# A change to a kernel

A Trainium2 kernel in raw Bass. Each change is traced through the code before it is run; then its result is given, and at the end why.

## The inputs

From the reference program:

~~~python
kernel_name = 'mk_hybrid_d1_jaxref_r8_807b40'
~~~

The reference program's inputs, by name, type and shape:

~~~text
L0_attn_a_x: float32 [2, 2048, 128]
L0_attn_a_w_qkv: float32 [128, 3072]
L0_attn_a_w_conv: float32 [16, 1, 13, 1]
L0_attn_a_w_fc: float32 [1024, 128]
L0_attn_a_b_fc: float32 [128]
L0_attn_b_W_attn: float32 [128, 384]
L0_attn_b_b_attn: float32 [384]
L0_attn_b_W_proj: float32 [128, 128]
L0_attn_b_b_proj: float32 [128]
L0_ffn_w_gate: float32 [352, 128]
L0_ffn_w_up: float32 [352, 128]
L0_ffn_w_down: float32 [128, 352]
~~~

## The kernel

This version passes the check below. Parts that the changes do not touch are left out, as marked.

~~~python
from contextlib import ExitStack
import concourse.bass as bass
from concourse import mybir
F32 = mybir.dt.float32
BF16 = mybir.dt.bfloat16
ALU = mybir.AluOpType
ACT = mybir.ActivationFunctionType
AX = mybir.AxisListType.X
P = 128
B, N = 2, 2048
NT = N // P
TILES = B * NT
H, DH, M = 16, 64, 32
SEG = N // M
# ... lines 15 to 23 left out
HG = 4
U = HG * B
CH = H * DH // P
# ... lines 27 to 29 left out
F = 352
NWT = 6 * P + F
FK = (P, P, F - 2 * P)
BLK = 16
PN = TILES // 2
QN = TILES // 4
FILL = 4
HB, D = 16, 8
QD = 4
# ... lines 39 to 41 left out
VW = D + HR * D
RND = 4194304.0
# ... lines 44 to 49 stand in the diff
LIN_FILL = {27: -4, 28: -3, 29: -2, 30: -1}
TIE = 1.0 - 2.0 ** -23
SQ = (RND / 6.0) ** 0.5
def build(nc, x_d, wqkvT_d, band_d, wfc_d, bfc_d, wattn_d, battn_d, wproj_d, bproj_d,
          wg_d, wu_d, wd_d, eye_d, scaled_eye_d, tri_d, blockmask_d, headones_d, rowhead_d, valid_d, centre_d, out_d):
    with ExitStack() as ctx:
# ... lines 56 to 62 left out
        def need(eng, name, value):
            if not (isinstance(value, int) and value <= 0):
                eng.wait_ge(s[name], value)
        X = sb("X", [P, TILES, P])
        eye_store = sb("eye", [P, P + 2])
        eye = eye_store[:, 0:P]
# ... lines 69 to 80 left out
        a_bd, aT_bd, wqkvT = (arena[:, k:k + n].rearrange("p (u c) -> p u c", c=P) for k, n in
# ... lines 82 to 87 left out
        hT = [xnt[:, (8 + 6 * k) * P:(14 + 6 * k) * P].rearrange("p (k c n) -> p k c n", k=2, c=3) for k in range(2)]
# ... lines 89 to 91 left out
        qkM, kqM = (t[:, :].rearrange("p (h c) -> p h c", h=H) for t in (qbd1, wqkv))
# ... lines 93 to 97 left out
        G1_store = sb("G1", [P, B * HM])
        G1 = G1_store[:, :].rearrange("p (b n) -> p b n", b=B)
# ... lines 100 to 102 left out
        Mh = early1[:, 0:H * P].rearrange("p (h n) -> p h n", h=H)
        G3 = early1[:, H * P:].rearrange("p (b n) -> p b n", b=B)
        blk_store = sb("blk", [P, 3 * NWT // BLK])
        a2s = sb("a2s", [P, 5, U])
        small = sb("small", [P, 4])
# ... lines 108 to 127 left out
        wn, wq = S1[:, 0:NWT], A1[:, 0:NWT]
        kv, prod = late[:, 0:NWT], late[:, NWT:2 * NWT]
        wguT = sb("wguT", [P, 2 * F])
        wdT = sb("wdT", [P, 3, P])
        xoff = sb("xoff", [P, QD * P], BF16)
        hoff_store = sb("hoff", [P, 4 * F], BF16)
        hoff = [hoff_store[:, 2 * k * F:2 * (k + 1) * F] for k in range(2)]
        offset = hoff_store[:, 0:NWT]
        blk = blk_store[:, :].rearrange("p (k n) -> p k n", k=3)
        xblk = sb("xblk", [P, 3, QD * P // BLK])
        hblk = [sb("hblk0", [P, 3, 2 * F // BLK]), sb("hblk1", [P, 3, 2 * F // BLK])]
# ... lines 139 to 159 left out
        ps = ctx.enter_context(nc.psum_tensor("ps", [P, 8, 512], F32))
        psf = ps[:, :, :].rearrange("p a b -> p (a b)")
        def banks(k, n, width):
            return psf[:, k * 512:(k + n) * 512].rearrange("p (u n) -> p u n", n=width)
# ... lines 164 to 178 left out
        def ffn_pairs(p, n):
            return p * PN + n
        def ffn_quads(p, n):
            return p * QN + n
# ... lines 183 to 244 left out
        def _(g):
# ... lines 246 to 299 left out
                layernorm_moments(0, q)
            g.wait_ge(s["band_loaded"], 16 * 2)
# ... lines 302 to 307 stand in the diff
               op=ALU.mult).then_inc(s["w_quant"], 1)
            g.wait_ge(s["mh_done"], 2)
# ... lines 310 to 316 left out
            def bfc_add(q):
                tt(out=X[:, q * QD:(q + 1) * QD, :], in0=X[:, q * QD:(q + 1) * QD, :],
                   in1=bfc[:, :].unsqueeze(1).broadcast_to([P, QD, P]), op=ALU.add).then_inc(s["bfc_added"], 1)
            g.wait_ge(s["wT_done"], 1)
# ... lines 321 to 328 left out
            def lin_bias(q):
                g.wait_ge(s["lin_xb_done"], q + 1)
                tt(out=X[:, q * QD:(q + 1) * QD, :], in0=X[:, q * QD:(q + 1) * QD, :],
                   in1=bproj[:, :].unsqueeze(1).broadcast_to([P, QD, P]), op=ALU.add).then_inc(s["lin_bias_added"], 1)
# ... lines 333 to 345 left out
            for n in range(TILES):
                if n % QD == 0 and n > 0:
                    layernorm_moments(1, n // QD - 1)
                if n in ATT_FILL:
                    step0(ATT_FILL[n])
# ... lines 351 to 359 stand in the diff
                    lin_cap(0, ek, "lin_ek_done", "lin_ek_capped")
                if r == 16:
# ... lines 362 to 367 left out
            for n in range(TILES):
                q, phase = (n + 1) // QD + 1, (n + 1) % QD
# ... lines 370 to 387 left out
        def _(a):
# ... lines 389 to 397 left out
            def xnT_copy(q):
                b, t = divmod(q * QD, NT)
                a.wait_ge(s["xnT_done"], q + 1)
                act(xl[:, b, t // 2 * 4:t // 2 * 4 + 2 * QD].rearrange("p (t k) -> p t k", k=2), quad_banks(q)[:, :, P:P + 2],
                    ACT.Copy).then_inc(s["xl_copied"], 1)
                act(XNT[:, b, HALO + t * P:HALO + (t + QD) * P].rearrange("p (k c) -> p k c", c=P), quad_banks(q)[:, :, 0:P],
                    ACT.Copy).then_inc(s["xnT_copied"], 1)
            def product_copy(t, g):
                a.wait_ge(s["pairs_done"], g + 1)
                act(t[:, g % 4 * 4:g % 4 * 4 + 4, :], banks(pair_bank(g), 1, P), ACT.Copy).then_inc(s["pairs_copied_act"], 1)
            def g_copy(t, k, bank):
                a.wait_ge(s["g_done"], k + 1)
                act(t[:, :, k % 2 * HM // 2:(k % 2 + 1) * HM // 2].rearrange("p b (h m) -> p b h m", m=M),
                    ps[:, bank, :].rearrange("p (h b m) -> p b h m", b=B, m=M), ACT.Copy,
                    scale=DH ** -0.5 / SEG).then_inc(s["g_copied"], 1)
            for q in range(QN):
                normalise_tiles(q)
                if q > 0:
# ... lines 416 to 448 stand in the diff
            def att1_copy(w):
# ... lines 450 to 461 stand in the diff
                    newton_y(i + 1, 0)
                att1_exp(2 * i + 1)
# ... lines 464 to 472 left out
            def att3_copies(n):
                for k in (1, 3):
                    a.wait_ge(s["p3T_done"], 4 * n + k + 1)
                    act(P3T[:, 4 * k:4 * k + 4, :], banks(5, 1, P), ACT.Copy).then_inc(s["p3T_copied_act"], 1)
            def att3_value(n):
                a.wait_ge(s["av_done"], n + 1)
                a.wait_ge(s["s3_recip"], n + 1)
                act(y3[:, unit(n)[2], :], ps[:, 6, 0:P], ACT.Copy, scale=m3[:, 2, n % B:n % B + 1]).then_inc(s["y3_done"], 1)
            def w3_copy(b, k):
                a.wait_ge(s["w3_done"], 3 * b + k + 1)
                act(of_batch((y3T, Fv, W3)[k], b), banks(W3_BANKS[b][k], 1, P), ACT.Copy).then_inc(s["w3_copied"], 1)
# ... lines 484 to 508 left out
            def ffn(p):
# ... lines 510 to 528 left out
                def hT_copy(r):
                    n = ffn_pairs(p, r)
                    need(a, "f_down", n - 1)
                    for k in range(2):
                        a.wait_ge(s["fh_T"], 2 * n + k + 1)
                        act(hT[r % 2][:, k, :, :], ps[:, T_BANK + k, 0:3 * P].rearrange("p (c n) -> p c n", c=3),
                            ACT.Copy).then_inc(s["fh_T_copied"], 1)
                def down_copy(r):
                    n = ffn_pairs(p, r)
                    a.wait_ge(s["f_down"], n + 1)
                    act(X[:, 2 * r:2 * r + 2, :], ps[:, T_BANK + 1, 0:2 * P].rearrange("p (k c) -> p k c", k=2), ACT.Copy).then_inc(s["f_x_done"], 1)
                def offset_x(q):
# ... lines 541 to 543 left out
                    act(xoff[:, :], ps[:, X_BANK, :], ACT.Square, scale=SQ).then_inc(s["fx_offset"], 1)
                    a.wait_ge(s["fx_offset"], 2 * n + 1)
                    act(xoff[:, :], xoff[:, :], ACT.Identity, bias=lnc[:, 3:4]).then_inc(s["fx_offset"], 1)
                def offset_h(r):
                    n = ffn_pairs(p, r)
                    a.wait_ge(s["fh_ratio"], n + 1)
                    need(a, "fh_grid", n - 1)
                    act(hoff[r % 2][:, :].rearrange("p (k n) -> p k n", k=2), up_banks(r), ACT.Square, scale=SQ).then_inc(s["fh_offset"], 1)
                    a.wait_ge(s["fh_offset"], 2 * n + 1)
                    act(hoff[r % 2][:, :], hoff[r % 2][:, :], ACT.Identity, bias=lnc[:, 3:4]).then_inc(s["fh_offset"], 1)
                def last_square(k):
                    a.wait_ge(s["fh_ratio"], ffn_pairs(p, PN) + k)
                    act(hoff[1][:, k * F:(k + 1) * F], up_banks(PN - 1)[:, k, :], ACT.Square, scale=SQ).then_inc(s["fh_offset"], 1)
                def last_offset(k):
                    a.wait_ge(s["fh_offset"], 2 * ffn_pairs(p, PN - 1) + 2 * k + 1)
                    act(hoff[1][:, k * F:(k + 1) * F], hoff[1][:, k * F:(k + 1) * F], ACT.Identity,
                        bias=lnc[:, 3:4]).then_inc(s["fh_offset"], 1)
                def last_turn_copy(k):
                    n = ffn_pairs(p, PN - 1)
                    need(a, "f_down", n - 1)
                    a.wait_ge(s["fh_T"], 2 * n + k + 1)
                    act(hT[1][:, k, :, :], ps[:, LAST_T[k], 0:3 * P].rearrange("p (c n) -> p c n", c=3), ACT.Copy).then_inc(s["fh_T_copied"], 1)
                def last_copy(k):
                    a.wait_ge(s["f_down"], ffn_pairs(p, PN) + k)
                    act(X[:, TILES - 2 + k, :], ps[:, LAST_OUT[k], 0:P], ACT.Copy).then_inc(s["f_x_done"], 1)
# ... lines 569 to 584 left out
                def step(r):
                    q = (r + FILL) // 2
                    if p == 1 and r >= PN - 1:
                        last_step(r)
# ... lines 589 to 596 stand in the diff
                        xT_copy(q - 1)
                    if r % 2 == 0 and q < QN:
                        offset_x(q)
                    if r % 2 and q + 1 < QN:
# ... lines 601 to 608 stand in the diff
            (step0, normalise0), (step1, normalise1) = ffn(0), ffn(1)
            def lin_norm(q):
                a.wait_ge(s["moment_step"], 2 * TILES + (q + 1) * QD)
                need(a, "lin_xT_done", q)
                for k in range(QD):
                    t = q * QD + k
                    last = act(xb[:, k, :], X[:, t, :], ACT.Identity, scale=rstd[:, t:t + 1], bias=shift[:, t:t + 1])
                last.then_inc(s["lin_xb_done"], 1)
            def lin_xbT(q):
                a.wait_ge(s["lin_xT_done"], q + 1)
                need(a, "lin_v_done", q)
                act(xbT, ps[:, turn_bank(q), :], ACT.Copy).then_inc(s["lin_xbT_copied"], 1)
            def lin_exp_q(q):
                a.wait_ge(s["lin_q_done"], q + 1)
                need(a, "lin_phq_done", q)
                act(eq, ps[:, FRONT_B, :], ACT.Exp, bias=bias_qk[:, 0:1]).then_inc(s["lin_eq_done"], 1)
            def lin_exp_k(q):
                a.wait_ge(s["lin_k_done"], q + 1)
                need(a, "lin_phk_done", q)
                act(ek, ps[:, FRONT_A, :], ACT.Exp, bias=bias_qk[:, 1:2]).then_inc(s["lin_ek_done"], 1)
            def lin_pk(q):
                a.wait_ge(s["lin_pkT_done"], q + 1)
                need(a, "lin_state_added", lin_states((q - 1) * QD))
                act(pk[q % 2], ps[:, FRONT_A, :].rearrange("p (k c) -> p k c", c=P), ACT.Copy).then_inc(s["lin_pk_copied"], 1)
            def lin_spread(q):
                a.wait_ge(s["lin_rden_done"], q + 1)
                need(a, "lin_rdenT_done", q)
                act(rdenB.rearrange("p (k h i) -> p k h i", k=QD, i=D), rden.unsqueeze(3).broadcast_to([P, QD, HB, D]),
                    ACT.Copy).then_inc(s["lin_rden_spread"], 1)
            def lin_raw(n):
                a.wait_ge(s["lin_s23_done"], n + 1)
                need(a, "lin_masked_pool", n)
                act(raw.rearrange("p (a n) -> p a n", a=2), ps[:, SCORE_BANK + 2:SCORE_BANK + 4, :], ACT.Copy).then_inc(s["lin_raw_copied"], 1)
            def lin_yT(n):
                a.wait_ge(s["lin_num_done"], n + 1)
                need(a, "lin_proj_done", n - 1)
                act(ynT[n % 2], ps[:, NUM_BANK, 0:P], ACT.Copy).then_inc(s["lin_yT_copied"], 1)
# ... lines 646 to 649 left out
            for r in range(PN + 3):
                step0(r)
                if r == 11:
# ... lines 653 to 667 stand in the diff
                if n + 1 < TILES:
                    lin_raw(n + 1)
                if q < TILES // QD:
                    if phase == 0:
# ... lines 672 to 684 left out
                if n == 26:
                    a.wait_ge(s["lin_qn_done"], QN)
# ... lines 687 to 692 left out
        def _(v):
            tt, ts, stt = nc.vector.tensor_tensor, nc.vector.tensor_scalar, nc.vector.scalar_tensor_tensor
            reduce, copy, recip = nc.vector.tensor_reduce, nc.vector.tensor_copy, nc.vector.reciprocal
# ... lines 696 to 704 left out
            def product_copy(t, g):
                v.wait_ge(s["pairs_done"], g + 1)
                copy(out=t[:, g % 4 * 4:g % 4 * 4 + 4, :], in_=banks(pair_bank(g), 1, P)).then_inc(s["pairs_copied_dve"], 1)
# ... lines 708 to 721 left out
            reduce(out=blk[:, 0, :], in_=by_block(wn), axis=AX, op=ALU.max, apply_absolute_value=True).then_inc(s["w_chain"], 1)
# ... lines 723 to 728 left out
            stt(out=by_block(kv), in0=by_block(wn), scalar=TIE, in1=blk[:, 1, :].unsqueeze(2).broadcast_to([P, NWT // BLK, BLK]),
                op0=ALU.mult, op1=ALU.mult).then_inc(s["w_chain"], 1)
            product_copy(qkM, 4)
            v.wait_ge(s["w_abs"], 1)
# ... lines 733 to 739 stand in the diff
            v.wait_ge(s["a2_chain"], 1)
            tt(out=a2[:, :, :], in0=scores2, in1=a2s[:, 0, :].unsqueeze(2).broadcast_to([P, U, M]),
               op=ALU.subtract).then_inc(s["a2_shifted"], 1)
            v.wait_ge(s["a2_exp"], 1)
            reduce(out=a2s[:, 1, :], in_=a2[:, :, :], axis=AX, op=ALU.add).then_inc(s["a2_chain"], 1)
            v.wait_ge(s["a2_chain"], 2)
            recip(out=a2s[:, 2, :], in_=a2s[:, 1, :]).then_inc(s["a2_chain"], 1)
            v.wait_ge(s["a2_chain"], 3)
            v.wait_ge(s["filled"], 1)
            for c in range(4):
                k = slice(32 * c, 32 * c + 32)
                last = tt(out=a_bd[k, :, 32 * c:32 * c + 32], in0=a2[k, :, :], in1=a2s[k, 2, :].unsqueeze(2).broadcast_to([32, U, M]),
                          op=ALU.mult)
            last.then_inc(s["abd_done"], 1)
# ... lines 754 to 763 stand in the diff
            reduce(out=row[:, 0:2], in_=ps[0:1, 2, 0:2 * P].rearrange("p (k n) -> p k n", n=P), axis=AX,
                   op=ALU.max).then_inc(s["a2_chain"], 1)
# ... lines 766 to 770 left out
            copy(out=small[:, 2:3], in_=ps[:, 2, 2 * P:2 * P + 1]).then_inc(s["norm_copied"], 1)
            v.wait_ge(s["norm_copied"], 1)
            ts(out=zT[:, :, :], in0=a_bd, scalar1=small[:, 2:3], scalar2=None, op0=ALU.mult).then_inc(s["z0_done"], 1)
# ... lines 774 to 778 left out
            def att1_shift(w):
                scores = att1_heads(ps[0:WI, score_bank(w), :])
                v.wait_ge(s["s1_done"], w + 1)
                reduce(out=att1_row(0, w), in_=scores, axis=AX, op=ALU.max).then_inc(s["s1_max"], 1)
                v.wait_ge(s["s1_max"], w + 1)
                need(v, "a1_done", w - NW + 1)
                tt(out=att1_heads(S1v[:, w % NW, :]), in0=scores, in1=att1_row(0, w).unsqueeze(2).broadcast_to([WI, H, M]),
                   op=ALU.subtract).then_inc(s["s1_shifted"], 1)
            def att1_sum(w):
                v.wait_ge(s["s1_exp"], w + 1)
                reduce(out=att1_row(1, w), in_=att1_heads(S1v[:, w % NW, :]), axis=AX, op=ALU.add).then_inc(s["s1_sum"], 1)
# ... lines 790 to 794 left out
                    ts(out=att1_row(3, w), in0=att1_row(2, w), scalar1=valid[:, w % WN:w % WN + 1], scalar2=None,
                       op0=ALU.mult).then_inc(s["s1_scale"], 1)
# ... lines 797 to 802 stand in the diff
                for hf in range(2):
                    v.wait_ge(s[done], 2 * i + hf + 1)
                    tt(out=t1[:, 4 * hf:4 * hf + 4, :], in0=kI[:, stage, :].unsqueeze(1).broadcast_to([P, 4, P]),
                       in1=banks(4 + hf, 1, P), op=ALU.subtract).then_inc(s[f"poly{stage}"], 1)
            def newton_zT(i):
                for hf in range(2):
                    v.wait_ge(s["zT_done"], 2 * i + hf + 1)
# ... lines 810 to 823 stand in the diff
                reduce(out=m3[:, 0, n % B:n % B + 1], in_=psf[:, 0:N], axis=AX, op=ALU.max, negate=True).then_inc(s["s3_max"], 1)
# ... lines 825 to 844 left out
            def att_out(n):
                v.wait_ge(s["att_out_done"], n + 1)
                tt(out=X[:, n, :], in0=ps[:, OUT_BANK + n % 2, 0:P], in1=X[:, n, :], op=ALU.add).then_inc(s["att_x_done"], 1)
            def ffn(p):
# ... lines 849 to 852 left out
                def scale(name, b, largest, n, free):
# ... lines 854 to 883 left out
                def gated(r):
# ... lines 885 to 887 left out
                    tt(out=up_banks(r), in0=up_banks(r), in1=pair(xnt[:, k:k + 2 * F]), op=ALU.mult).then_inc(s["f_h"], 1)
                def absmax_h(r):
                    v.wait_ge(s["f_h"], ffn_pairs(p, r + 1))
# ... lines 891 to 898 left out
                def move_h(r):
# ... lines 900 to 902 left out
                    tt(out=pair(hmoved[r % 2]), in0=up_banks(r), in1=pair(hoff[r % 2][:, :]), op=ALU.add).then_inc(s["fh_moved"], 1)
                last = up_banks(PN - 1)
                last_blocks = last.rearrange("p k (b j) -> p k b j", j=BLK)
                last_largest = up_banks(PN - 1, F, F // BLK)
# ... lines 907 to 913 stand in the diff
                    tt(out=last[:, k, :], in0=last[:, k, :], in1=sil[2 + k], op=ALU.mult).then_inc(s["f_h"], 1)
                    v.wait_ge(s["f_h"], ffn_pairs(p, PN) + k)
                    reduce(out=last_largest[:, k, :], in_=last_blocks[:, k, :, :], axis=AX, op=ALU.max,
                           apply_absolute_value=True).then_inc(s["fh_absmax"], 1)
# ... lines 918 to 924 stand in the diff
                    recip(out=last_blk(1, k), in_=last_blk(2, k)).then_inc(s["fh_inverse"], 1)
                    v.wait_ge(s["fh_inverse"], n)
                    stt(out=last_blocks[:, k, :, :], in0=last_blocks[:, k, :, :], scalar=TIE,
                        in1=last_blk(1, k).unsqueeze(2).broadcast_to([P, F // BLK, BLK]), op0=ALU.mult,
                        op1=ALU.mult).then_inc(s["fh_ratio"], 1)
                def last_move(k):
                    v.wait_ge(s["fh_offset"], 2 * ffn_pairs(p, PN - 1) + 2 * k + 2)
                    need(v, "fh_grid", ffn_pairs(p, PN - 2))
                    tt(out=last_of(hmoved[1], k), in0=last[:, k, :], in1=last_of(hoff[1], k), op=ALU.add).then_inc(s["fh_moved"], 1)
                def last_quantise(k):
                    v.wait_ge(s["fh_moved"], ffn_pairs(p, PN) + 2 * k)
                    tt(out=last_of(hmoved[1], k), in0=last_of(hmoved[1], k), in1=last_of(hoff[1], k),
                       op=ALU.subtract).then_inc(s["fh_moved"], 1)
                    v.wait_ge(s["fh_moved"], ffn_pairs(p, PN) + 2 * k + 1)
                    need(v, "fh_T", 2 * ffn_pairs(p, PN - 2))
                    tt(out=hquant[1][:, k, :].rearrange("p (b j) -> p b j", j=BLK), in0=last_of(hmoved[1], k).rearrange("p (b j) -> p b j", j=BLK),
                       in1=last_blk(2, k).unsqueeze(2).broadcast_to([P, F // BLK, BLK]), op=ALU.mult).then_inc(s["last_quant"], 1)
# ... lines 942 to 986 left out
            step0, step1 = ffn(0), ffn(1)
# ... lines 988 to 996 left out
            def lin_scan(q):
                v.wait_ge(s["lin_phk_done"], q + 1)
                need(v, "lin_qk_done", q - 1)
                fresh = q % (NT // QD) == 0
                if not fresh:
                    v.wait_ge(s["lin_kcum_done"], q)
                nc.vector.tensor_tensor_scan(out=kcum[q % 2], data0=one[:, 0:1].broadcast_to([P, QW]), data1=phk[q % 2],
                                             initial=0.0 if fresh else kcum[1 - q % 2][:, QW - 1:QW], op0=ALU.mult,
                                             op1=ALU.add).then_inc(s["lin_kcum_done"], 1)
# ... lines 1006 to 1013 left out
            def lin_den(q):
                v.wait_ge(s["lin_den_done"], q + 1)
                ts(out=den, in0=ps[:, FRONT_B, 0:QD * HB].rearrange("p (k h) -> p k h", h=HB), scalar1=1e-6, scalar2=None,
                   op0=ALU.add).then_inc(s["lin_den_copied"], 1)
                v.wait_ge(s["lin_den_copied"], q + 1)
                need(v, "lin_rden_spread", q)
                recip(out=rden, in_=den).then_inc(s["lin_rden_done"], 1)
# ... lines 1021 to 1024 left out
            def lin_qbd(q):
                v.wait_ge(s["lin_qn_done"], q + 1)
                for h in range(HR):
                    last = ts(out=qbd[q % 2][:, h, :], in0=qn[q % 2], scalar1=rowhead[:, h:h + 1], scalar2=None, op0=ALU.mult)
                last.then_inc(s["lin_qbd_done"], 1)
            def lin_mask(n):
                v.wait_ge(s["lin_s01_done"], n + 1)
                need(v, "lin_num_done", n - 1)
                tt(out=masked[n % 2][:, 0:8, :], in0=psf[:, SCORE_BANK * QW:(SCORE_BANK + 2) * QW].rearrange("p (h t) -> p h t", t=P),
                   in1=tri[:, :].unsqueeze(1).broadcast_to([P, 8, P]), op=ALU.mult).then_inc(s["lin_masked_dve"], 1)
# ... lines 1035 to 1038 left out
            def lin_out(n):
                v.wait_ge(s["lin_proj_done"], n + 1)
                v.wait_ge(s["lin_bias_added"], n // QD + 1)
                tt(out=X[:, n, :], in0=ps[:, NUM_BANK, 0:P], in1=X[:, n, :], op=ALU.add).then_inc(s["lin_x_done"], 1)
# ... lines 1043 to 1045 left out
            for n in range(TILES):
# ... lines 1047 to 1051 left out
                if n in ATT_FILL:
                    step0(ATT_FILL[n])
# ... lines 1054 to 1062 stand in the diff
                    v.wait_ge(s["vbd_zeroed"], 2)
                    ts(out=bias_qk[:, 2:4], in0=bias_qk[:, 0:2], scalar1=1.0, scalar2=None, op0=ALU.add).then_inc(s["lin_bias_qk"], 1)
# ... lines 1065 to 1076 stand in the diff
                    lin_out(n - 1)
                if q < TILES // QD and phase == 3:
# ... lines 1079 to 1088 stand in the diff
                    lin_scan(q)
                    if n > 0:
                        lin_v(q)
                if q < TILES // QD and phase == 2:
# ... lines 1093 to 1104 left out
        def _(pe):
            mm, tp = nc.tensor.matmul, nc.tensor.transpose
# ... lines 1107 to 1137 left out
            pe.wait_ge(s["xnT_copied"], QN - 1)
            pe.wait_ge(s["xl_copied"], QN)
            landmark_products(kqM, 0, 0)
            pe.wait_ge(s["pairs_copied_dve"], 4)
            landmark_products(kqM, 1, 1)
            pair_products(1, 1)
            pe.wait_ge(s["xnT_copied"], QN)
            pe.wait_ge(s["g_copied"], 2)
            for b in range(B):
                for c in range(4):
                    last = mm(banks(2, 1, M)[32 * c:32 * c + 32, 0:U, :].rearrange("p (g b) m -> p g b m", b=B)[:, :, b, :], xl[:, b, :],
                              G1[:, b, :].rearrange("p (g c m) -> p g c m", c=4, m=M)[:, :, c, :], start=True, stop=True)
            last.then_inc(s["sim2_done"], 1)
# ... lines 1151 to 1175 stand in the diff
                              start=True, stop=True)
                last.then_inc(s[name], 1)
            def att1_scores(w):
                b = w // WN
                need(pe, "s1_shifted", w)
                mm(ps[0:WI, score_bank(w), :], XNT[:, b, w % WN * WO:w % WN * WO + WI], G1[:, b, :], start=True,
                   stop=True).then_inc(s["s1_done"], 1)
            def att1_conv(w):
                pe.wait_ge(s["a1_done"], w + 1)
                need(pe, "conv_copied", w if w < LEAD - 2 else w - 1)
                for g in range(HG):
                    for c in range(4):
                        h = 4 * g + c
                        last = mm(ps[32 * c:32 * c + 32, conv_bank(w), g * WO:(g + 1) * WO], A1v[:, w % NW, h * M:(h + 1) * M],
# ... lines 1190 to 1201 stand in the diff
            def newton_zT(i):
                for hf in range(2):
                    pe.wait_ge(s["poly2"], 2 * i + hf + 1)
                    need(pe, "zT_copied", 2 * i - 1 + hf)
                    if i == 0:
# ... lines 1207 to 1231 stand in the diff
                att1_scores(2 * i + 1)
                if i + 1 < ITERS:
# ... lines 1234 to 1312 left out
            def ffn(p):
                def x_transposes(q, r):
                    n = ffn_quads(p, q)
                    pe.wait_ge(s["fx_quant"], n + 1)
# ... lines 1317 to 1320 left out
                def gate(t):
                    n = ffn_tiles(p, t)
                    pe.wait_ge(s["fx_T_copied"], ffn_quads(p, t // QD + 1))
                    need(pe, "f_silu", n)
                    mm(ps[:, GATE_BANK, 0:F], xT[t // QD % 2][:, t % QD, :], wguT[:, 0:F], start=True, stop=True).then_inc(s["f_gate"], 1)
                def up(t):
                    r = t // 2
                    need(pe, "fh_moved", ffn_pairs(p, max(r - 1, 0)))
                    mm(up_banks(r)[:, t % 2, :], xT[t // QD % 2][:, t % QD, :], wguT[:, F:2 * F], start=True, stop=True).then_inc(s["f_up"], 1)
                def h_transposes(r):
                    n = ffn_pairs(p, r)
                    pe.wait_ge(s["fh_quant"], n + 1)
                    need(pe, "fx_T_copied", ffn_quads(p, min((r + 5) // 2, QN)))
                    need(pe, "fh_T_copied", 2 * n)
                    for k in range(2):
                        if k == 1:
                            need(pe, "f_x_done", n)
# ... lines 1338 to 1352 stand in the diff
                        last = tp(ps[0:FK[c], LAST_T[k], c * P:(c + 1) * P], hquant[1][:, k, c * P:c * P + FK[c]], eye[:, :])
                    last.then_inc(s["fh_T"], 1)
                def last_down(k):
                    pe.wait_ge(s["fh_T_copied"], 2 * ffn_pairs(p, PN - 1) + k + 1)
                    for c in range(3):
                        last = mm(ps[:, LAST_OUT[k], 0:P], hT[1][0:FK[c], k, c, :], wdT[0:FK[c], c, :], start=(c == 0), stop=False)
                    last = mm(ps[:, LAST_OUT[k], 0:P], eye[:, :], X[:, TILES - 2 + k, :], start=False, stop=True)
                    last.then_inc(s["f_down"], 1)
# ... lines 1361 to 1369 stand in the diff
                        return
                    if 0 <= r + 1 < PN:
                        gate(2 * r + 3)
                    if r % 2 == 0 and 0 < q <= QN:
# ... lines 1374 to 1376 left out
                        up(2 * r + 3)
                    if 0 <= r - 2 < PN:
# ... lines 1379 to 1384 stand in the diff
            step0, step1 = ffn(0), ffn(1)
            def lin_transposes(q):
                pe.wait_ge(s["lin_xb_done"], q + 1)
                need(pe, "lin_den_copied" if q == 1 else "lin_qn_done", q)
                for k in range(QD):
                    last = tp(ps[:, turn_bank(q), k * P:(k + 1) * P], xb[:, k, :], eye[:, :])
                last.then_inc(s["lin_xT_done"], 1)
            def lin_q_mm(q):
                pe.wait_ge(s["lin_xbT_copied"], q + 1)
                need(pe, "lin_den_copied", q)
                mm(ps[:, FRONT_B, :], wattn[:, 0:P], xbT, start=True, stop=True).then_inc(s["lin_q_done"], 1)
            def lin_k_mm(q):
                need(pe, "lin_qn_done", q)
                mm(ps[:, FRONT_A, :], wattn[:, P:2 * P], xbT, start=True, stop=True).then_inc(s["lin_k_done"], 1)
# ... lines 1399 to 1407 left out
            def lin_den_mms(q):
                pe.wait_ge(s["lin_qk_done"], q + 1)
                pe.wait_ge(s["lin_v_copied"], q + 1)
                for k in range(QD):
                    last = mm(ps[:, FRONT_B, k * HB:(k + 1) * HB], qk[:, k * P:(k + 1) * P], headones[:, :], start=True, stop=True)
                last.then_inc(s["lin_den_done"], 1)
            def lin_rdenT(q):
                pe.wait_ge(s["lin_rden_spread"], q + 1)
                pe.wait_ge(s["lin_pk_copied"], q + 1)
                for k in range(QD):
                    last = tp(ps[:, FRONT_A, k * P:(k + 1) * P], rdenB[:, k * P:(k + 1) * P], eye[:, :])
                last.then_inc(s["lin_rdenT_done"], 1)
            def lin_scores(n):
                q, k = divmod(n, QD)
                pe.wait_ge(s["lin_qbd_done"], q + 1)
                need(pe, "lin_masked_dve", n)
                for r in range(RG):
                    if r == 2:
                        need(pe, "lin_raw_copied", n)
                    last = mm(ps[:, SCORE_BANK + r, :].rearrange("p (h t) -> p h t", t=P), phk[q % 2][32 * r:32 * r + 32, k * P:(k + 1) * P],
                              qbd[q % 2][32 * r:32 * r + 32, :, k * P:(k + 1) * P], start=True, stop=True)
                    if r == 1:
                        last.then_inc(s["lin_s01_done"], 1)
                last.then_inc(s["lin_s23_done"], 1)
# ... lines 1432 to 1453 left out
            def lin_proj(n):
                pe.wait_ge(s["lin_yT_copied"], n + 1)
                mm(ps[:, NUM_BANK, 0:P], ynT[n % 2], wproj[:, :], start=True, stop=True).then_inc(s["lin_proj_done"], 1)
            for n in range(TILES):
# ... lines 1458 to 1464 left out
                if n in ATT_FILL:
                    step0(ATT_FILL[n])
            pe.wait_ge(s["b_loaded"], 16 * 8)
# ... lines 1468 to 1475 stand in the diff
                    lin_transposes(0)
                if r == 14:
                    pe.wait_ge(s["f_silu"], ffn_tiles(0, TILES))
                    lin_q_mm(0)
# ... lines 1480 to 1490 stand in the diff
                q, phase = (n + 1) // QD + 1, (n + 1) % QD
                front = q < TILES // QD
                if n + 1 < TILES:
                    lin_scores(n + 1)
# ... lines 1495 to 1521 left out
def kernel(**inputs):
# ... lines 1523 to 1532 left out
    eye = np.eye(P, dtype=np.float32)
# ... lines 1534 to 1556 left out
~~~

## The check

Each version is built for the chip and then run in the instruction-level simulator with its race detector on. The run must end, and the outputs must be finite and agree with the reference within bounds. A version can fail by a data race, a semaphore race, a deadlock, NaN or inf, wrong values, a read of memory that it has not written, or a refusal by the build. The simulator fills memory that was never written with NaN and refuses most reads of bytes that still belong to an earlier tile. The race detector takes semaphore waits and drains, with what follows from them, as order. Queue order serves between TensorE's matmuls and transposes, except in the row-tile case below; on another engine it does not order a compute instruction's write after an earlier compute instruction's read, whatever the distance. It also counts as data races, when nothing orders them, two engines on one PSUM bank and 32-partition quadrant, reads included; two matmuls from different row tiles of one tiling mode into one bank and quadrant; and two Pool instructions in which different Q7 cores both read or both write the same 16 partitions, the cores being counted from each operand's start partition. A wait on an engine's compute instruction covers its earlier compute instructions. Most reads of SBUF or PSUM bytes last written under another tensor's name are refused, padding included.

## Change 1, to the kernel above

~~~diff
--- before.py
+++ after.py
@@ -44,6 +44,7 @@
 RND_MIN = RND * (1.0 + 2.0 ** -7)
 GATE_BANK, X_BANK, T_BANK, OUT_BANK = 0, 7, 5, 5
 LAST_T, LAST_OUT = (0, 7), (1, 2)
+MH_BANKS = (6, 2)
 W3_BANKS = ((0, 1, 2), (3, 0, 1))
 FRONT_A, FRONT_B, SCORE_BANK, STATE_BANK, NUM_BANK = 7, 0, 1, 5, 6
 ATT_FILL = {13: -4, 19: -3, 25: -2, 31: -1}
@@ -302,6 +303,7 @@
             tt(out=band[:, :, :], in0=band[:, :, :], in1=centre[:, :].unsqueeze(1).broadcast_to([WI, H, WO]),
                op=ALU.add).then_inc(s["band_done"], 1)
             g.wait_ge(s["w_chain"], 6)
+            g.wait_ge(s["abd_done"], 1)
             tt(out=wn, in0=prod, in1=offset[:, :], op=ALU.subtract).then_inc(s["w_grid"], 1)
             g.wait_ge(s["w_grid"], 1)
             tt(out=blocks(wq), in0=blocks(wn), in1=blk[:, 2, :].unsqueeze(2).broadcast_to([P, NWT // BLK, BLK]),
@@ -351,9 +353,9 @@
             layernorm_moments(1, QN - 1)
             g.wait_ge(s["b_loaded"], 16 * 8)
             for r in range(PN + 3):
-                step0(r)
                 if r == 16:
                     lin_qk(0)
+                step0(r)
                 finish0(r)
                 if r == 15:
                     lin_cap(0, eq, "lin_eq_done", "lin_eq_capped")
@@ -416,33 +418,33 @@
                     xnT_copy(q - 1)
             xnT_copy(QN - 1)
             product_copy(qkM, 5)
+            g_copy(G1, 0, 0)
             a.wait_ge(s["w_chain"], 4)
             act(offset[:, 0:NWT], kv[:, 0:NWT], ACT.Abs, scale=RND).then_inc(s["w_abs"], 1)
-            g_copy(G1, 0, 0)
             g_copy(G1, 1, 1)
             product_copy(qkM, 7)
+            product_copy(qkM, 6)
             a.wait_ge(s["a2_shifted"], 1)
             act(a2[:, :, :], a2[:, :, :], ACT.Exp, scale=1.0 / SEG).then_inc(s["a2_exp"], 1)
             g_copy(G3, 2, 3)
             g_copy(G3, 3, 4)
             a.wait_ge(s["aT_done"], 1)
             act(aT_bd[:, 0:4, :], banks(0, 1, P), ACT.Copy).then_inc(s["aT_copied"], 1)
-            a.wait_ge(s["aT_summed"], 1)
+            a.wait_ge(s["aT_summed"], 2)
             act(aT_bd[:, 4:8, :], banks(1, 1, P), ACT.Copy).then_inc(s["aT_copied"], 1)
             def weights_copy():
                 a.wait_ge(s["wT_done"], 1)
-                act(wguT[:, :].rearrange("p (g n) -> p g n", g=2), ps[:, 5:7, 0:F], ACT.Copy)
-                act(wdT[:, 0:2, :], ps[:, 7, 0:2 * P].rearrange("p (c n) -> p c n", n=P), ACT.Copy)
-                act(wdT[0:FK[2], 2, :], ps[0:FK[2], 7, 2 * P:3 * P], ACT.Copy).then_inc(s["wT_copied"], 1)
-            weights_copy()
+                act(wguT[:, :].rearrange("p (g n) -> p g n", g=2), ps[:, 0:2, 0:F], ACT.Copy)
+                act(wdT[:, 0:2, :], ps[:, 3, 0:2 * P].rearrange("p (c n) -> p c n", n=P), ACT.Copy)
+                act(wdT[0:FK[2], 2, :], ps[0:FK[2], 3, 2 * P:3 * P], ACT.Copy).then_inc(s["wT_copied"], 1)
             def mh_copy(k):
-                a.wait_ge(s["mh_done"], k + 1)
-                act(Mh[:, CH * k:CH * (k + 1), :], banks(3 * k + 3, 2, P), ACT.Copy).then_inc(s["mh_copied"], 1)
+                a.wait_ge(s["mh_done"], 2)
+                act(Mh[:, CH * k:CH * (k + 1), :], banks(MH_BANKS[k], 2, P), ACT.Copy).then_inc(s["mh_copied"], 1)
             def newton_y(i, hf):
                 a.wait_ge(s["Y_done"], 2 * i + hf + 1)
                 if i == 0:
                     a.wait_ge(s["norm_copied"], 1)
-                act(y[:, 4 * hf:4 * hf + 4, :], banks(hf, 1, P), ACT.Copy, scale=0.25 if i else small[:, 2:3]).then_inc(s["y_copied"], 1)
+                act(y[:, 4 * hf:4 * hf + 4, :], banks(hf if i else 4 + hf, 1, P), ACT.Copy, scale=0.25 if i else small[:, 2:3]).then_inc(s["y_copied"], 1)
             def att1_exp(w):
                 a.wait_ge(s["s1_shifted"], w + 1)
                 act(S1v[:, w % NW, :], S1v[:, w % NW, :], ACT.Exp).then_inc(s["s1_exp"], 1)
@@ -450,12 +452,15 @@
                 a.wait_ge(s["conv_done"], w + 1)
                 act(AT[:, :, w * WO:(w + 1) * WO], ps[:, conv_bank(w), 0:HG * WO].rearrange("p (g n) -> p g n", g=HG),
                     ACT.Copy).then_inc(s["conv_copied"], 1)
+            a.wait_ge(s["w_grid"], 1)
             for hf in range(2):
                 newton_y(0, hf)
+            mh_copy(1)
             mh_copy(0)
-            mh_copy(1)
             for i in range(ITERS):
                 att1_exp(2 * i)
+                if i == 0:
+                    weights_copy()
                 if i > 0:
                     att1_copy(2 * i - 2)
                 if i + 1 < ITERS:
@@ -589,8 +594,14 @@
                         return
                     if 0 <= r + 1 < PN:
                         silu(2 * r + 2)
+                    if p == 0 and r == PN + 1:
+                        lin_spread(0)
+                        lin_xbT(1)
                     if 0 <= r - 2 < PN:
                         hT_copy(r - 2)
+                    if p == 0 and r == PN - 1:
+                        lin_exp_q(0)
+                        lin_exp_k(0)
                     if 0 <= r + 1 < PN:
                         silu(2 * r + 3)
                     if r % 2 == 0 and 0 < q <= QN:
@@ -601,8 +612,12 @@
                         normalise(q + 1)
                     if 0 <= r < PN:
                         offset_h(r)
+                    if p == 0 and r == PN:
+                        lin_norm(1)
+                        lin_pk(0)
                     if p == 0 and r == PN + 1:
-                        lin_spread(0)
+                        lin_exp_q(1)
+                        lin_raw(0)
                     if 0 <= r - 2 < PN and (p == 0 or r < PN - 2):
                         down_copy(r - 2)
                 return step, normalise
@@ -653,15 +668,6 @@
                     lin_norm(0)
                 if r == 14:
                     lin_xbT(0)
-                if r == 15:
-                    lin_exp_q(0)
-                    lin_exp_k(0)
-                    lin_norm(1)
-                if r == 16:
-                    lin_pk(0)
-            lin_xbT(1)
-            lin_exp_q(1)
-            lin_raw(0)
             lin_exp_k(1)
             for n in range(TILES):
                 q, phase = (n + 1) // QD + 1, (n + 1) % QD
@@ -733,7 +739,6 @@
             ts(out=offset[:, :], in0=offset[:, :], scalar1=RND_MIN, scalar2=None, op0=ALU.max).then_inc(s["w_chain"], 1)
             v.wait_ge(s["w_chain"], 5)
             tt(out=prod, in0=kv, in1=offset[:, :], op=ALU.add).then_inc(s["w_chain"], 1)
-            product_copy(qkM, 6)
             scores2 = banks(2, 1, M)[:, 0:U, :]
             v.wait_ge(s["sim2_done"], 1)
             reduce(out=a2s[:, 0, :], in_=scores2, axis=AX, op=ALU.max).then_inc(s["a2_chain"], 1)
@@ -754,10 +759,10 @@
             tt(out=a2s[:, 3, :], in0=a2s[:, 1, :], in1=a2s[:, 2, :], op=ALU.mult).then_inc(s["a2_chain"], 1)
             v.wait_ge(s["a2_chain"], 4)
             reduce(out=small[:, 0:1], in_=a2s[:, 3, :], axis=AX, op=ALU.max).then_inc(s["a2_chain"], 1)
-            v.wait_ge(s["aT_done"], 1)
-            reduce(out=a2s[:, 4, 4:8], in_=banks(1, 1, P), axis=AX, op=ALU.add).then_inc(s["aT_summed"], 1)
             v.wait_ge(s["aT_copied"], 1)
             reduce(out=a2s[:, 4, 0:4], in_=banks(0, 1, P), axis=AX, op=ALU.add).then_inc(s["aT_summed"], 1)
+            v.wait_ge(s["aT_done"], 2)
+            reduce(out=a2s[:, 4, 4:8], in_=banks(1, 1, P), axis=AX, op=ALU.add).then_inc(s["aT_summed"], 1)
             v.wait_ge(s["aT_summed"], 2)
             reduce(out=small[:, 1:2], in_=a2s[:, 4, :], axis=AX, op=ALU.max).then_inc(s["sums_done"], 1)
             v.wait_ge(s["sums_rows_done"], 1)
@@ -797,6 +802,7 @@
             def newton_first(i):
                 for hf in range(2):
                     v.wait_ge(s["y_copied"], 2 * i + hf + 1)
+                    need(v, "zT_done", 2 * i - 1 + hf if i else 0)
                     tt(out=t1[:, 4 * hf:4 * hf + 4, :], in0=kI[:, 0, :].unsqueeze(1).broadcast_to([P, 4, P]),
                        in1=y[:, 4 * hf:4 * hf + 4, :], op=ALU.subtract).then_inc(s["poly0"], 1)
             def newton_poly(i, stage, done):
@@ -810,14 +816,24 @@
                     ts(out=zT[:, 4 * hf:4 * hf + 4, :], in0=banks(6 + hf, 1, P), scalar1=0.25, scalar2=None,
                        op0=ALU.mult).then_inc(s["zT_copied"], 1)
             v.wait_ge(s["band_done"], 1)
+            v.wait_ge(s["w_quant"], 1)
+            newton_first(0)
             for i in range(ITERS):
-                newton_first(i)
-                att1_shift(2 * i)
+                if i > 1:
+                    newton_first(i)
+                if i > 0:
+                    att1_shift(2 * i)
                 newton_poly(i, 1, "U_done")
+                if i == 0:
+                    att1_shift(2 * i)
+                    newton_poly(i, 2, "V_done")
                 att1_sum(2 * i)
-                newton_poly(i, 2, "V_done")
+                if i > 0:
+                    newton_poly(i, 2, "V_done")
                 att1_shift(2 * i + 1)
                 att1_sum(2 * i + 1)
+                if i == 0:
+                    newton_first(1)
                 newton_zT(i)
             def att3_max(n):
                 v.wait_ge(s["s3_done"], n + 1)
@@ -907,7 +923,7 @@
                 def last_of(t, k):
                     return t[:, k * F:(k + 1) * F]
                 def last_blk(c, k):
-                    return hblk[1][:, c, k * F // BLK:(k + 1) * F // BLK]
+                    return (xblk, hblk[1])[k][:, c, 0:F // BLK]
                 def last_gated(k):
                     v.wait_ge(s["f_silu"], ffn_tiles(p, TILES - 1 + k))
                     v.wait_ge(s["f_up"], ffn_tiles(p, TILES - 1 + k))
@@ -918,7 +934,10 @@
                 def last_ratio(k):
                     n = ffn_pairs(p, PN) + k
                     v.wait_ge(s["fh_absmax"], n)
-                    need(v, "fh_quant", ffn_pairs(p, PN - 2))
+                    if k == 0:
+                        v.wait_ge(s["fx_quant"], ffn_quads(p, QN))
+                    if k == 1:
+                        v.wait_ge(s["fh_quant"], ffn_pairs(p, PN - 2))
                     ts(out=last_blk(2, k), in0=last_largest[:, k, :], scalar1=1.0 / 6.0, scalar2=1e-12, op0=ALU.mult,
                        op1=ALU.max).then_inc(s["fh_scale"], 1)
                     v.wait_ge(s["fh_scale"], n)
@@ -1054,9 +1073,12 @@
             v.wait_ge(s["att_x_done"], TILES)
             tile_stats(1, TILES - 1)
             for r in range(PN + 3):
+                if r == PN + 1:
+                    lin_den(0)
                 if r == PN + 2:
                     lin_qn(0)
                     lin_qbd(0)
+                    lin_mask(0)
                 step0(r)
                 if r == 14:
                     v.wait_ge(s["b_loaded"], 16 * 8)
@@ -1065,12 +1087,9 @@
                 if r == 15:
                     v.wait_ge(s["lin_bias_qk"], 1)
                     lin_phi(0)
+                    lin_scan(0)
                 if r == 16:
-                    lin_scan(0)
                     lin_v(0)
-                if r == 17:
-                    lin_den(0)
-            lin_mask(0)
             for n in range(TILES):
                 q, phase = (n + 1) // QD + 1, (n + 1) % QD
                 if n > 0:
@@ -1079,10 +1098,10 @@
                     lin_qn(q)
                 if n + 1 < TILES:
                     lin_mask(n + 1)
+                if q < TILES // QD and phase == 3:
+                    lin_qbd(q)
                 if n > 0:
                     lin_stats(n - 1)
-                if q < TILES // QD and phase == 3:
-                    lin_qbd(q)
                 if q < TILES // QD and (phase == 0 or n == 0):
                     lin_phi(q)
                 if q < TILES // QD and phase == 1:
@@ -1151,25 +1170,29 @@
             pe.wait_ge(s["pairs_copied_dve"], 5)
             pe.wait_ge(s["pairs_copied_act"], 1)
             landmark_products(qkM, 3, 0)
-            pe.wait_ge(s["pairs_copied_dve"], 6)
-            pe.wait_ge(s["pairs_copied_act"], 2)
+            pe.wait_ge(s["pairs_copied_act"], 3)
             landmark_products(qkM, 4, 1)
             pe.wait_ge(s["abd_done"], 1)
-            for u in range(U):
-                last = tp(banks(0, 2, P)[:, u, :], a_bd[:, u, :], eye[:, :])
-            last.then_inc(s["aT_done"], 1)
-            pe.wait_ge(s["w_quant"], 1)
-            for g in range(2):
+            for hf in range(2):
+                for u in range(4):
+                    last = tp(banks(hf, 1, P)[:, u, :], a_bd[:, 4 * hf + u, :], eye[:, :])
+                last.then_inc(s["aT_done"], 1)
+            def sum_rows():
+                pe.wait_ge(s["sums_done"], 1)
+                for k in range(2):
+                    last = mm(ps[0:1, 2, k * P:(k + 1) * P], small[:, k:k + 1], eye[:, :], start=True, stop=True)
+                last.then_inc(s["sums_rows_done"], 1)
+            def weight_turns():
+                pe.wait_ge(s["w_quant"], 1)
+                pe.wait_ge(s["y_copied"], 2)
+                pe.wait_ge(s["mh_copied"], 1)
+                for g in range(2):
+                    for c in range(3):
+                        tp(ps[:, g, c * P:c * P + FK[c]], wq[0:FK[c], (3 * g + c) * P:(3 * g + c + 1) * P],
+                           eye[0:FK[c], 0:FK[c]])
                 for c in range(3):
-                    tp(ps[:, 5 + g, c * P:c * P + FK[c]], wq[0:FK[c], (3 * g + c) * P:(3 * g + c + 1) * P],
-                       eye[0:FK[c], 0:FK[c]])
-            for c in range(3):
-                last = tp(ps[0:FK[c], 7, c * P:(c + 1) * P], wq[:, 6 * P + c * P:6 * P + c * P + FK[c]], eye[:, :])
-            last.then_inc(s["wT_done"], 1)
-            pe.wait_ge(s["sums_done"], 1)
-            for k in range(2):
-                last = mm(ps[0:1, 2, k * P:(k + 1) * P], small[:, k:k + 1], eye[:, :], start=True, stop=True)
-            last.then_inc(s["sums_rows_done"], 1)
+                    last = tp(ps[0:FK[c], 3, c * P:(c + 1) * P], wq[:, 6 * P + c * P:6 * P + c * P + FK[c]], eye[:, :])
+                last.then_inc(s["wT_done"], 1)
             def product(bank, lhsT, rhs, hf, name):
                 for u in range(4):
                     last = mm(banks(bank + hf, 1, P)[:, u, :], lhsT[:, 4 * hf + u, :], rhs[:, 4 * hf + u, :],
@@ -1190,12 +1213,12 @@
                                   band[:, h, :], start=True, stop=True)
                 last.then_inc(s["conv_done"], 1)
             def newton_mid(i, stage, name):
-                if i == 0 and stage == 0:
-                    pe.wait_ge(s["mh_copied"], 1)
                 for hf in range(2):
                     pe.wait_ge(s[f"poly{stage}"], 2 * i + hf + 1)
                     product(4, y, t1, hf, name)
             def newton_y(i):
+                if i == 0:
+                    pe.wait_ge(s["wT_copied"], 1)
                 for hf in range(2):
                     pe.wait_ge(s["poly2"], 2 * i + hf + 1)
                     product(0, y, t1, hf, "Y_done")
@@ -1207,25 +1230,32 @@
                         pe.wait_ge(s["z0_done"], 1)
                         pe.wait_ge(s["mh_copied"], 2)
                     product(6, t1, zT, hf, "zT_done")
-            pe.wait_ge(s["aT_copied"], 2)
             for hf in range(2):
-                product(0, aT_bd, aT_bd, hf, "Y_done")
+                pe.wait_ge(s["aT_copied"], hf + 1)
+                product(4, aT_bd, aT_bd, hf, "Y_done")
+                if hf == 0:
+                    sum_rows()
             pe.wait_ge(s["norm_done"], 1)
             mm(ps[:, 2, 2 * P:2 * P + 1], ones[:, :], row[:, 3:4], start=True, stop=True).then_inc(s["norm_spread"], 1)
             pe.wait_ge(s["a_loaded"], 16 * 2)
             pe.wait_ge(s["g_copied"], 4)
-            pe.wait_ge(s["wT_copied"], 1)
+            pe.wait_ge(s["norm_copied"], 1)
             for c in range(CH):
                 for k in range(2):
-                    last = mm(banks(3 * k + 3, 2, P)[:, c, :], wqkvT[DH * k:DH * (k + 1), 2 * CH + c, :],
+                    last = mm(banks(MH_BANKS[k], 2, P)[:, c, :], wqkvT[DH * k:DH * (k + 1), 2 * CH + c, :],
                               wfc[DH * k:DH * (k + 1), c, :], start=True, stop=True)
                     if c == CH - 1:
                         last.then_inc(s["mh_done"], 1)
             pe.wait_ge(s["band_done"], 1)
             pe.wait_ge(s["norm_copied"], 1)
             for i in range(ITERS):
-                att1_scores(2 * i)
+                if i > 0:
+                    att1_scores(2 * i)
                 newton_mid(i, 0, "U_done")
+                if i == 0:
+                    pe.wait_ge(s["mh_copied"], 1)
+                    att1_scores(0)
+                    weight_turns()
                 if i > 0:
                     att1_conv(2 * i - 2)
                 newton_mid(i, 1, "V_done")
@@ -1338,15 +1368,18 @@
                         for c in range(3):
                             last = tp(ps[0:FK[c], T_BANK + k, c * P:(c + 1) * P], hquant[r % 2][:, k, c * P:c * P + FK[c]], eye[:, :])
                         last.then_inc(s["fh_T"], 1)
+                def down_half(r, k):
+                    for c in range(3):
+                        last = mm(ps[:, T_BANK + 1, k * P:(k + 1) * P], hT[r % 2][0:FK[c], k, c, :], wdT[0:FK[c], c, :],
+                                  start=(c == 0), stop=False)
+                    last = mm(ps[:, T_BANK + 1, k * P:(k + 1) * P], eye[:, :], X[:, 2 * r + k, :], start=False, stop=True)
+                    if k == 1:
+                        last.then_inc(s["f_down"], 1)
                 def down_mms(r):
-                    n = ffn_pairs(p, r)
-                    pe.wait_ge(s["fh_T_copied"], 2 * n + 2)
                     for k in range(2):
-                        for c in range(3):
-                            last = mm(ps[:, T_BANK + 1, k * P:(k + 1) * P], hT[r % 2][0:FK[c], k, c, :], wdT[0:FK[c], c, :],
-                                      start=(c == 0), stop=False)
-                        last = mm(ps[:, T_BANK + 1, k * P:(k + 1) * P], eye[:, :], X[:, 2 * r + k, :], start=False, stop=True)
-                    last.then_inc(s["f_down"], 1)
+                        if k == 0:
+                            pe.wait_ge(s["fh_T_copied"], 2 * ffn_pairs(p, r) + 2)
+                        down_half(r, k)
                 def last_turn(k):
                     pe.wait_ge(s["last_quant"], k + 1)
                     for c in range(3):
@@ -1361,9 +1394,11 @@
                 def step(r):
                     q = (r + FILL) // 2
                     if p == 1 and r == PN:
-                        for k in range(2):
-                            last_turn(k)
-                        down_mms(r - 2)
+                        last_turn(0)
+                        pe.wait_ge(s["fh_T_copied"], 2 * ffn_pairs(p, r - 2) + 2)
+                        down_half(r - 2, 0)
+                        last_turn(1)
+                        down_half(r - 2, 1)
                         for k in range(2):
                             last_down(k)
                     if p == 1 and r >= PN:
@@ -1379,6 +1414,10 @@
                         down_mms(r - 2)
                     if 0 <= r + 2 < PN:
                         gate(2 * r + 4)
+                    if p == 0 and r == PN:
+                        lin_den_mms(0)
+                        lin_transposes(1)
+                        lin_rdenT(0)
                     if 0 <= r - 1 < PN:
                         h_transposes(r - 1)
                 return step
@@ -1468,8 +1507,6 @@
             for r in range(PN + 3):
                 if r < 2:
                     pe.wait_ge(s["att_x_done"], TILES - 1 + r)
-                if r == 17:
-                    lin_den_mms(0)
                 step0(r)
                 if r == 13:
                     pe.wait_ge(s["fx_moved"], ffn_quads(0, QN))
@@ -1480,11 +1517,10 @@
                     lin_k_mm(0)
                 if r == 15:
                     lin_v_mms(0)
-            lin_rdenT(0)
-            lin_transposes(1)
-            lin_q_mm(1)
-            pe.wait_ge(s["fh_moved"], ffn_pairs(0, PN))
-            lin_scores(0)
+                if r == 16:
+                    lin_q_mm(1)
+                    pe.wait_ge(s["fh_moved"], ffn_pairs(0, PN))
+                    lin_scores(0)
             lin_k_mm(1)
             pe.wait_ge(s["f_x_done"], PN)
             for n in range(TILES):
~~~

### Trace

1. The hunks in order.
- `MH_BANKS = (6, 2)` is added.
- Pool waits `abd_done` before the `wn` write, and `lin_qk(0)` precedes `step0(16)`.
- ACT setup: `g_copy(G1, 0, 0)` moves before `w_abs`, ACT takes `product_copy(qkM, 6)`, and `aT_summed` becomes 2. Weight copies read banks 0, 1, 3; `mh_copy` reads 6/7 and 2/3; the first `newton_y` reads 4/5. A `w_grid` wait is added, `mh_copy(1)` goes first, and `weights_copy` follows `att1_exp(0)`.
- ACT tail: linear work moves into steps 15, 16, 17.
- DVE: product 6 leaves, the row sums swap, the Newton order changes with a `zT_done` wait, and `last_blk` uses `xblk` for k=0. `lin_den`, `lin_mask`, `lin_scan` and `lin_qbd` move.
- PE: `aT_done` is raised per half. `sum_rows`, `weight_turns`, `down_half` and new MH waits appear, and linear work moves into step 16 and right after it.

2. Does the product count still match? The setup copies on DVE now end with `product_copy(qkM, 4)`, the fifth. ACT copies 5, 7, 6, so PE's `pairs_copied_act >= 3` covers heads 8 to 15 before `landmark_products(qkM, 4, 1)`. `landmark_products(qkM, 3, 0)` needs products 4 and 5, and waits for dve 5 and act 1. The earlier `g_copy(G1, 0, 0)` waits `g_done` 1. The printed PE waits before it are met by `xnT_copy`, which ACT issues earlier on its own queue, so no cycle shows.

3. Transposes of `a_bd`: bank 0 raises `aT_done` 1, bank 1 raises 2. ACT reads bank 0 after 1. DVE reads bank 0 after `aT_copied` 1, then bank 1 after `aT_done` 2. ACT reads bank 1 only after `aT_summed` 2. No two engines share a bank.

4. Can `sum_rows` block the second product? PE has `product(4, aT_bd, aT_bd, 0)` behind `aT_copied` 1, then waits `sums_done`. That needs `aT_summed` 2, hence both transposes, already issued. ACT's `aT_copied` 2 needs the same, so there is no cycle. Bank 4's G3 copy precedes `aT_copied` 1 on ACT. Bank 2's score read by DVE precedes `abd_done`.

5. MH products: k=0 uses rows 0 to 63 and banks 6/7; k=1 uses rows 64 to 127 and banks 2/3. The row tiles have separate banks, as the Trainium skill's PSUM page requires. Bank 2's last reader is DVE, closed by `pe.wait_ge(s["norm_copied"], 1)`. Bank 3's is closed by `g_copied` 4. `banks(…, 2, P)` gives 8 units for CH = 8. Both copies wait `mh_done` 2. The first increment of `mh_copied` is `mh_copy(1)`, which frees banks 2/3, and value 2 frees 6/7 before `product(6, …)`.

6. Iteration 0. DVE waits `w_quant`, then `newton_first(0)` waits `y_copied` 1 and 2. PE `newton_mid(0, 0)` writes banks 4/5 only after `poly0`, hence after ACT read them. PE waits `mh_copied` 1, runs `att1_scores(0)`, then `weight_turns` into banks 0, 1, 3. Banks 0/1 were released by `aT_copied` 2 and `sums_done`; bank 3 by `mh_copied` 1.

7. ACT: `att1_exp(0)` waits `s1_shifted` 1. DVE reaches it after `U_done` 2 and `s1_done` 1, both issued. `weights_copy` then waits `wT_done`, and PE's `newton_y(0)` waits `wT_copied` before overwriting 0/1. But `att1_scores(1)` is issued before that wait. Does it use bank 3? `score_bank` is left out. The need on `s1_shifted >= w` serializes each score against the previous one, which fits a single bank 2. It cannot be proved from the printed lines.

8. `wq` is A1 and `wn` is S1. The S1 write in `att1_shift(0)` follows DVE's `w_quant` wait. Pool still has `g.wait_ge(s["wT_done"], 1)` before later work; the A1 writer is left out. `wT_done` needs only `y_copied`, `mh_copied` and `w_quant`, all earlier on their queues.

9. Does `newton_first(1)` overwrite live t1? It waits `zT_done` 1 for half 0 and 2 for half 1, after both the Y and zT products of that half. For i=2 the values are 3 and 4. `newton_first(1)` runs once, since the loop has `if i > 1`. ACT's `newton_y(1, 0)` needs `Y_done` 3; poly2 was issued beforehand, so it proceeds, then `att1_exp(1)` meets `s1_shifted` 2. There is no cycle.

10. z0 is now written without PE having waited `w_quant` first. Whether zT overlaps the weight scratch is in lines left out. y has its `w_grid` wait and t1 its `w_quant` wait. The storage of zT stays open.

11. FFN 1 tail. `last_blk(c, 0)` uses 22 of `xblk`'s 32 columns, after `fx_quant` reached `ffn_quads(p, QN)`, so the x users are finished. For k=1, `fh_quant` at `ffn_pairs(p, 14)` covers pair 13, the last user of `hblk[1]`. `down_half(14, 0)` and `(14, 1)` write bank 6 around `last_turn(1)` in bank 7. The group of half 0 is closed before half 1 starts, so clearing bits harms nothing. `f_down` rises once, at k=1.

12. FFN 0 tail, r=15. ACT `lin_exp_q(0)` needs `lin_q_done` 1, which PE issues after step 14 once `f_silu` is 32; ACT produced that in its own step 14. PE `down_mms(13)` needs `hT_copy(13)`, which precedes the exps. `lin_scan(0)` follows `lin_phi(0)` on DVE, and Pool's `lin_qk(0)` now comes before step 16.

13. r=16. PE does `down_mms(14)`, then `lin_den_mms(0)`, waiting `lin_v_copied` 1 after DVE step 16. `lin_transposes(1)` needs `lin_xb_done` 2 (ACT step 16) and `lin_den_copied` 1 (DVE before step 17). `lin_rdenT(0)` needs ACT's `lin_spread(0)` in step 17. ACT gets there because `down_copy(14)` needs only `f_down` 15, already issued. `h_transposes(15)` then finds `f_x_done` 15.

14. After step 16 PE issues `lin_q_mm(1)`, fed by `lin_xbT(1)`, then `lin_scores(0)`, waiting `lin_qbd_done` 1, raised before DVE step 18. ACT `lin_raw(0)` waits for it ahead of `down_copy(15)`. Would DVE step 17 need `f_x_done` 16? Those lines are left out. PE reaches pair 15's down product in step 17, and the loop runs to PN + 2 = 18, which suits statistics one step later. On that reading DVE reaches `lin_qbd(0)`, and the chain runs through.

15. PSUM in the tail: scores take banks 1 to 4 after `fh_moved` at `ffn_pairs(0, PN)`. Bank 7 goes `lin_pk` then `lin_rdenT` behind `lin_pk_copied`. Bank 0's denominator read is closed by `lin_den_copied`. The SBUF homes of eq, ek, raw and masked are left out; an overlap with hT or the SiLU scratch would race, but no printed line shows one.

16. In the main loop `lin_qbd(q)` follows `lin_mask(n + 1)`, whose `lin_s01_done` wait covers all older scores of group q - 2.

17. Weighing: no fault is found in the printed lines. The riskiest new access is the weight transposes into bank 3 and banks 0/1, closed by `pe.wait_ge(s["mh_copied"], 1)` before and `pe.wait_ge(s["wT_copied"], 1)` after. The remaining risk is a hidden alias (a data race) or a hidden wait in DVE step 17 (a deadlock). The forecast is a pass.

Verdict before the run: it passes the check (chance of passing: 71 in 100).

### Result

The version failed with a data race.

~~~text
RaceCondition: Single-core race (core 0)
WRITE(hoff) without proper synchronization with prior op READ(hoff) which is Pool instruction #349, but this WRITE is only synchronized with Pool instructions through #348.
Prior Instruction I-908 :  PL TensorTensor wait:S[fh_quant]>=29 out=[dt.float32@G1_set:[[1024, 128], [1, 704]]] in=[dt.float32@S1_set+704:[[1536, 128], [1, 704]], dt.bfloat16@hoff_set+704:[[1408, 128], [1, 704]]] op=AluOpType.subtract  update:S[fh_grid]++1
Current Instruction I-2375 : ACT Activation wait:S[fh_ratio]>=32 out=[dt.bfloat16@hoff_set+704:[[1408, 128], [1, 352]]] in=[dt.float32@ps_set+1536:[[4096, 128], [1, 352]], 0, 836.0924988699915, 0] func=ActivationFunctionType.Square  update:S[fh_offset]++1
~~~

## Trying a fix

The ACT write waits `fh_ratio` 32, which is `ffn_pairs(1, PN) + 0`: `last_square(0)` in FFN 1. Columns 704 to 1055 are the first half of `hoff[1]`. Pool instruction #349 still reads `hoff[1]`; its half and its wait for `fh_quant` 29 fit pair 13's grid step, number 29, whose increment likely makes `fh_grid` 30. Before the change, DVE waited `fh_quant` 30 in `last_ratio(0)`, after that read, before raising `fh_ratio` 32. The k == 0 branch now waits only `fx_quant`; that protects `xblk`, not `hoff[1]`. ACT must see the read finished. A wait for `fh_grid` 30 in `last_square` supplies this, as `offset_h` does, and leaves the new ratio order alone. `last_move` has its own `fh_grid` wait, `last_quantise` an `fh_T` wait, and `last_ratio(1)` keeps `fh_quant`.

~~~diff
--- before.py
+++ after.py
@@ -559,4 +559,5 @@
                 def last_square(k):
                     a.wait_ge(s["fh_ratio"], ffn_pairs(p, PN) + k)
+                    a.wait_ge(s["fh_grid"], ffn_pairs(p, PN - 2))
                     act(hoff[1][:, k * F:(k + 1) * F], up_banks(PN - 1)[:, k, :], ACT.Square, scale=SQ).then_inc(s["fh_offset"], 1)
                 def last_offset(k):
~~~

For p = 1 the new wait asks for `fh_grid` 30, the count that `last_move` already needs, so ACT writes `hoff[1]` only after Pool's read. Pool's grid step of pair 13 does not depend on `last_square`, and the kernel before the change waited for the later `fh_quant` 30 on this path, so a deadlock is unlikely. The remaining risk is another access in the left-out tail that leaned on the dropped wait. A pass is expected. Chance of passing: 88 in 100.

The patched version passed the check.

The run confirms that the `fh_grid` wait closes the race; the patched version was not run on a chip. The patch cures the fault and keeps the `xblk` split. It gives up the overlap of the half 0 square with Pool's grid step for pair 13. For k = 1 the wait adds nothing, because `last_ratio(1)` still waits for `fh_quant`. That pair 13's increment makes the count 30 rests on left-out Pool lines, as the try's "likely" marks.

## Why change 1 failed

The rule comes from the check: the detector takes semaphore waits and drains, with what follows from them, as order. Before the change, the `fh_quant` wait in `last_ratio`, run for both halves, gave the order Pool, DVE, ACT through `fh_scale`, `fh_inverse` and `fh_ratio`. It protected the offsets as well as the scales.

The Trainium skill's architecture overview says engines run in parallel and calls unsynchronised access to the same memory a real hazard. A chip could subtract a partly overwritten offset.

The trace in hindsight. Step 11 went wrong. It examined the new waits only as guards of the scale buffer: "after `fx_quant` reached `ffn_quads(p, QN)`, so the x users are finished", and for half 1 "the last user of `hblk[1]`". It did not ask what else the `fh_quant` wait removed from half 0 had guarded.

The printed code gave the clue. `last_square` writes `hoff[1]` behind `fh_ratio` alone, while `offset_h`, writing the same buffers, carries `need(a, "fh_grid", n - 1)`. The `fh_grid` wait in `last_move` is on DVE and comes after `last_offset`, too late to hold ACT's square. Asking what kept `last_square(0)` behind pair 13 would have led to the changed line in `last_ratio`.

Step 17 then ranked the weight transposes as riskiest and limited the remaining risk to hidden aliases and hidden waits. The missing wait was visible in the printed ACT lines.

To carry over. When a wait is removed or replaced, follow the old wait through the semaphores that come after it, and check every later access, such as the write in `last_square`, that relied on it for a different buffer.
